# A change to a kernel

A Trainium2 kernel in raw Bass. Each change is traced through the code before it is run; then its result is given, and at the end why.

## The kernel

This version passes the check below. Parts that the changes do not touch are left out, as marked.

~~~python
from contextlib import ExitStack
import numpy as np
import concourse.bass as bass
from concourse import mybir
F32 = mybir.dt.float32
F32R = mybir.dt.float32r
BF16 = mybir.dt.bfloat16
U8 = mybir.dt.uint8
I32 = mybir.dt.int32
I16 = mybir.dt.int16
ALU = mybir.AluOpType
ACT = mybir.ActivationFunctionType
AX = mybir.AxisListType
P = 128
LN_EPS = 1e-5
BIG = 2.0 ** 100
FAR = 2.0 ** 17
class Step:
    def __init__(self, ctx, nc, name, by=1):
        self.sem, self.by, self.count, self.waited = ctx.enter_context(nc.semaphore(name)), by, 0, {}
    def did(self, instruction):
        instruction.then_inc(self.sem, self.by)
        self.count += self.by
def need(engine, step, count=None):
    count = step.count if count is None else count
    if count > step.waited.get(engine, 0):
        engine.wait_ge(step.sem, count)
        step.waited[engine] = count
class Queue:
    def __init__(self, engine):
        self.engine, self.kept = engine, []
    def _keep(self, call, args, kwargs):
        entry = Entry(call, args, kwargs)
        self.kept.append(entry)
        return entry
    def matmul(self, *args, **kwargs):
        return self._keep(self.engine.matmul, args, kwargs)
    def transpose(self, *args, **kwargs):
        return self._keep(self.engine.transpose, args, kwargs)
    def wait_ge(self, *args):
        return self._keep(self.engine.wait_ge, args, {})
    def write(self, masked):
        for entry in self.kept:
            kwargs = dict(entry.kwargs)
            unmasked = kwargs.pop("unmasked", {})
            if not masked:
                if unmasked is None:
                    continue
                kwargs.update(unmasked)
            instruction = entry.call(*entry.args, **kwargs)
            for sem, by in entry.raised:
                instruction.then_inc(sem, by)
class Entry:
    def __init__(self, call, args, kwargs):
        self.call, self.args, self.kwargs, self.raised = call, args, kwargs, []
    def then_inc(self, sem, by):
        self.raised.append((sem, by))
def build(nc, x, ctxT, pad, pad_c_in, mask, maskT, WqT_in, WkT_in, WvT_in, WoT_in, bo, wgT_in, W1, b1T_in, W2, b2, out):
    pe, dve, act, pool, sp = nc.tensor, nc.vector, nc.scalar, nc.gpsimd, nc.sync
    NB, L, E = x.shape
    NE, _, F = W1.shape
    D = 16
    H = E // D
    TT = L // P
    KC = E // P
    NT = NB * TT
    HALF = 4 * D
    MQ = H * HALF // P
    MF = F // P
    OQ = 4
    OS = P // OQ
    SCALE = 1.0 / float(np.sqrt(D))
    TS = 256
    TOP = 2
    REGION = NT * P + TS
    EXTRA = (TOP * NT * P - NE) // TS
    NTILE = NE + EXTRA
    MORE = NT * P // TS - 1
    assert TT == 2 and KC == 2 and H == 16 and MQ == 8
    x_d = x.rearrange("n (t p) e -> n p t e", p=P)
    c_d = ctxT.rearrange("n (k p) l -> n p k l", p=P)
    m_d = mask.rearrange("n (t p) k -> n p t k", p=P)
    mT_d = maskT.rearrange("n (t p) q -> n p t q", p=P)
    out_d = out.rearrange("n (t p) e -> p (n t) e", p=P)
    lists = nc.dram_tensor("lists", [NE * REGION, E], F32, kind="Internal").ap()
    results = nc.dram_tensor("results", [NTILE * TS, E], F32, kind="Internal").ap()
    top = ExitStack()
    with top:
        def step(name, by=1):
            return Step(top, nc, name, by)
        def sb(ctx, name, shape, dt=F32):
            return ctx.enter_context(nc.sbuf_tensor(name, shape, dt))
        ident = sb(top, "ident", [P, P])
        x2 = sb(top, "x2", [P, NT, E])
        b1T = sb(top, "b1T", [P, NE * MF])
        less = sb(top, "less", [P, NE, NE])
        base = sb(top, "base", [P, NE])
        place = sb(top, "place", [P, NT, NE])
        chosen = sb(top, "chosen", [P, NT, NE], BF16)
        weight = sb(top, "weight", [P, NT, NE])
        run = sb(top, "run", [P, NE], BF16)
        onesb = sb(top, "onesb", [P, P], BF16)
        zero = sb(top, "zero", [P, TS // P, E])
        w1_in = [sb(top, "w1_in0", [P, KC, F])]
        w2_in = [sb(top, "w2_in0", [P, MF, E])]
        A = ExitStack()
        bank = [A.enter_context(nc.psum_tensor(f"bank{i}", [P, 512], F32)) for i in range(8)]
        s1_bank, s2_bank, pv_bank = bank[0:2], bank[2:4], bank[4]
        MISC = (5, 6, 7)
        WqT = [sb(A, f"WqT{i}", [P, KC, E], F32R) for i in range(2)]
        WkT = [sb(A, f"WkT{i}", [P, KC, E], F32R) for i in range(2)]
        WvT = [sb(A, f"WvT{i}", [P, KC, E], F32R) for i in range(2)]
        WoT = [sb(A, f"WoT{i}", [P, KC, E], F32R) for i in range(2)]
        WgT = sb(A, "WgT", [P, KC, NE])
        bo_b = sb(A, "bo_b", [P, E])
        padB = sb(A, "padB", [P, NT])
        padR = sb(A, "padR", [P, NB, L], BF16)
        identb = sb(A, "identb", [P, P], BF16)
        before = sb(A, "before", [P, P], BF16)
# ... lines 120 to 123 left out
        nbig = sb(A, "nbig", [P, 1])
        xin = [sb(A, f"xin{i}", [P, TT, E]) for i in range(2)]
        cin = [sb(A, f"cin{i}", [P, KC, L]) for i in range(2)]
        min_ = [sb(A, f"min{i}", [P, 2, TT, L], U8) for i in range(2)]
        stats = [sb(A, f"stats{i}", [P, TT, 6]) for i in range(2)]
        mv = [sb(A, f"mv{i}", [P, TT, 2]) for i in range(2)]
        ve = [sb(A, f"ve{i}", [P, TT]) for i in range(2)]
        rstd = [sb(A, f"rstd{i}", [P, TT]) for i in range(2)]
        free_ = sb(A, "free_", [P, TT])
        nanb = sb(A, "nanb", [P, NT])
        Bq = [sb(A, f"Bq{i}", [P, TT, L], BF16) for i in range(3)]
        Bk = [sb(A, f"Bk{i}", [P, TT, L], BF16) for i in range(3)]
        Q = [sb(A, f"Q{i}", [P, MQ, L], F32R) for i in range(3)]
        K = [sb(A, f"K{i}", [P, MQ, L], F32R) for i in range(3)]
        V = [sb(A, f"V{i}", [P, TT, H, OS]) for i in range(3)]
        any_mask = sb(A, "any_mask", [P, 1], I32)
        first = ExitStack()
        Wst = sb(first, "Wst", [P, 4, KC, E])
        pad_c = sb(first, "pad_c", [P, NT], U8)
        pad_r = sb(first, "pad_r", [P, NB, L], U8)
        masks_in = sb(first, "masks_in", [P, NB * L * L // P], U8)
        least = sb(first, "least", [P, 2])
        open_ = sb(first, "open_", [P, 1], BF16)
        rows16 = sb(first, "rows16", [P, D])
        rowsm = sb(first, "rowsm", [P, 1])
        ld_w = step("ld_w", 16)
        ld_x = [step(f"ld_x{i}", 16) for i in range(2)]
        ld_c = [step(f"ld_c{i}", 16) for i in range(2)]
        ld_m = [step(f"ld_m{i}", 16) for i in range(2)]
        ld_w1 = [step(f"ld_w1{i}", 16) for i in range(2)]
        ld_w2 = [step(f"ld_w2{i}", 16) for i in range(2)]
        st_list = [step(f"st_list{i}", 16) for i in range(2)]
        st_zero = step("st_zero", 16)
        ld_masks = step("ld_masks", 16)
        pe_flag, dve_flag = step("pe_flag"), step("dve_flag")
        pool_c = step("pool_c")
        dve_c = step("dve_c")
        pe_misc, act_misc, dve_misc = step("pe_misc"), step("act_misc"), step("dve_misc")
        act_bq, dve_bk, dve_lo = step("act_bq"), step("dve_bk"), step("dve_lo")
        pe_s1, dve_max = step("pe_s1"), step("dve_max")
        pe_s2, act_exp = step("pe_s2"), step("act_exp")
        pe_pv, dve_ot = step("pe_pv"), step("dve_ot")
        dve_ln, pool_ln, pool_x2 = step("dve_ln"), step("pool_ln"), step("pool_x2")
        dve_gate, act_gate = step("dve_gate"), step("act_gate")
        for i, w in enumerate((WkT_in, WqT_in, WvT_in, WoT_in)):
            ld_w.did(act.dma_start(Wst[:, i], w.rearrange("(k p) f -> p k f", p=P)))
        ld_w.did(act.dma_start(WgT[:], wgT_in.rearrange("(k p) e -> p k e", p=P)))
        ld_w.did(act.dma_start(b1T[:], b1T_in))
        ld_w.did(act.dma_start(bo_b[:], bo.rearrange("(o e) -> o e", o=1).to_broadcast([P, E])))
        ld_w.did(act.dma_start(pad_c[:], pad_c_in))
        ld_w.did(act.dma_start(pad_r[:].rearrange("p n l -> p (n l)"), pad.rearrange("(o n) l -> o (n l)", o=1)
                               .to_broadcast([P, NB * L])))
        made = {}
        def load(n):
            need(sp, dve_ln)
            need(sp, pool_ln)
            need(sp, pool_x2)
            need(sp, act_misc)
            need(sp, dve_lo)
            need(sp, act_bq)
            need(sp, dve_bk)
            ld_c[n % 2].did(sp.dma_start(cin[n % 2][:], c_d[n]))
            ld_x[n % 2].did(sp.dma_start(xin[n % 2][:], x_d[n]))
            ld_m[n % 2].did(sp.dma_start(min_[n % 2][:, 0], m_d[n]))
            ld_m[n % 2].did(sp.dma_start(min_[n % 2][:, 1], mT_d[n]))
        load(0)
        ld_masks.did(sp.dma_start(masks_in[:], mask.rearrange("n q k -> (n q k)").rearrange("(p f) -> p f", p=P)))
        load(1)
        pool_c.did(pool.memset(ident[:], 0.0))
        pool_c.did(pool.memset(half[:], -0.5))
        pool_c.did(pool.memset(nbig[:], -BIG))
        pool_c.did(pool.memset(less[:], 1.0))
        pool_c.did(pool.memset(before[:], 1.0))
        pool_c.did(pool.memset(onesb[:], 1.0))
        pool_c.did(pool.memset(run[:], 0.0))
        pool_c.did(pool.memset(zero[:], 0.0))
        for e in range(NE):
            pool_c.did(pool.memset(base[:, e:e + 1], float(e * REGION)))
        need(pool, pool_c)
        pool_c.did(pool.affine_select(out=ident[:], in_=ident[:], compare_op=ALU.not_equal, fill=1.0, base=0,
                                      pattern=[[-1, P]], channel_multiplier=1))
        pool_c.did(pool.affine_select(out=less[:], in_=less[:], compare_op=ALU.is_gt, fill=0.0, base=0,
                                      pattern=[[1, NE], [-1, NE]], channel_multiplier=0))
        pool_c.did(pool.affine_select(out=before[:], in_=before[:], compare_op=ALU.is_gt, fill=0.0, base=0,
                                      pattern=[[1, P]], channel_multiplier=-1))
        for i in range(3):
            pool_c.did(pool.memset(V[i][:, :, :, D:], 0.0))
        need(pool, pool_c)
        for i in range(3):
            pool_c.did(pool.memset(V[i][:, :, :, D:D + 1], 1.0))
        need(sp, pool_c)
        for e in range(NE):
            st_zero.did(sp.dma_start(lists[e * REGION:e * REGION + TS, :].rearrange("(t p) e -> p t e", p=P), zero[:]))
        ld_w1[0].did(sp.dma_start(w1_in[0][:], W1[0].rearrange("(k p) f -> p k f", p=P)))
        ld_w2[0].did(sp.dma_start(w2_in[0][:], W2[0].rearrange("(m p) d -> p m d", p=P)))
        need(dve, pool_c)
        i4 = ident[:].rearrange("p (a c d) -> p a c d", c=4, d=D)
        dve_c.did(dve.tensor_reduce(rows16[:], ident[:].rearrange("p (a h) -> p h a", h=D), AX.X, ALU.add))
        dve_c.did(dve.tensor_reduce(rowsm[:], i4[:, :, 0:2, :].rearrange("p a c d -> p a (c d)"), AX.XY, ALU.add))
        dve_c.did(dve.tensor_copy(identb[:], ident[:]))
        need(dve, dve_c)
        dve_c.did(dve.tensor_scalar(sel[:], rows16[:].rearrange("p (h o) -> p h o", o=1).to_broadcast([P, H, P]),
                                    rowsm[:], None, ALU.mult))
        features = ident[:].rearrange("p (s o d) -> p s o d", o=1, d=D).to_broadcast([P, P // D, 2, D])
        for part in range(2):
            for other in range(2):
                for rows_ in (pick_q[part][:, :, other::2, :], pick_k[part][:, :, 2 * other:2 * other + 2, :]):
                    dve_c.did(dve.tensor_scalar(rows_, features, float(part == other), None, ALU.mult))
        need(dve, ld_masks)
        need(dve, ld_w)
        dve_flag.did(dve.tensor_reduce(least[:, 0:1], masks_in[:].bitcast(I16), AX.X, ALU.min))
        dve_flag.did(dve.tensor_reduce(least[:, 1:2], pad_c[:], AX.X, ALU.min))
        need(dve, dve_flag)
        dve_flag.did(dve.scalar_tensor_tensor(open_[:], least[:, 0:1], 257.0, least[:, 1:2], ALU.is_ge, ALU.mult))
        need(pe, dve_flag)
        need(pe, pool_c)
        pe_flag.did(pe.matmul(bank[MISC[0]][:, 0:1], onesb[:], open_[:], start=True, stop=True))
        need(dve, pe_flag)
        dve_flag.did(dve.tensor_scalar(any_mask[:], bank[MISC[0]][:, 0:1], float(P), None, ALU.is_lt))
        need(pe, dve_flag)
        hidden_keys = pe.value_load(any_mask[0:1, 0:1], min_val=0, max_val=1)
        pe = Queue(nc.tensor)
        readers = {b: () for b in MISC}
        turns, given = list(MISC), []
        def take():
            if not turns:
                turns.append(given.pop(0))
            b = turns.pop(0)
            for stage, count in readers[b]:
                need(pe, stage, count)
            return b
        def claim():
            while not turns:
                yield
            return take()
        def give(b):
            readers[b] = ((act_misc, act_misc.count), (dve_misc, dve_misc.count))
            given.append(b)
        def parts(src, hi, lo):
            act_misc.did(act.activation(hi, src, ACT.Copy))
            need(dve, act_misc)
            dve_misc.did(dve.tensor_tensor(lo, src, hi.bitcast(F32), ALU.subtract))
        need(act, ld_w)
        need(dve, ld_w)
        need(pe, pool_c)
        need(pe, dve_c)
        for i, w in enumerate((WkT, WqT, WvT, WoT)):
            parts(Wst[:, i], w[0][:], w[1][:])
        need(pe, act_misc)
        need(pe, dve_misc)
        dve_misc.did(dve.tensor_scalar(padB[:], pad_c[:], BIG, None, ALU.mult))
        dve_misc.did(dve.tensor_scalar(padR[:], pad_r[:], BIG, -2.0 * BIG, ALU.mult, ALU.add))
        weights_done = dve_misc.count
        first.close()
        for engine in (act, dve, pool):
            need(engine, pe_misc)
            need(engine, dve_misc)
            need(engine, dve_c)
        xn = sb(A, "xn", [P, TT, E])
        xT = [sb(A, f"xT{i}", [P, KC, L], F32R) for i in range(2)]
        cT = [sb(A, f"cT{i}", [P, KC, L], F32R) for i in range(2)]
        flat = [[sb(A, f"flat{w}{i}", [P, KC, L], F32R) for i in range(2)] for w in range(2)]
        nmax = [sb(A, f"nmax{i}", [P, H, TT]) for i in range(2)]
        mrep = sb(A, "mrep", [P, TT, 2, 4, H])
        mT = [sb(A, f"mT{i}", [P, L], F32R) for i in range(2)]
        prob = [sb(A, f"prob{i}", [P, TT, L]) for i in range(3)]
        OT = [[sb(A, f"OT{i}{q}", [P, L]) for q in range(H // OQ)] for i in range(2)]
        rden = sb(A, "rden", [P, H])
        ao = sb(A, "ao", [P, TT, E])
        aT = [sb(A, f"aT{i}", [P, KC, L], F32R) for i in range(2)]
        x2n = [sb(A, f"x2n{i}", [P, TT, E]) for i in range(2)]
        yT = sb(A, "yT", [P, KC, L])
        lg = sb(A, "lg", [P, TT, NE])
        mx = sb(A, "mx", [P, TT])
        sm = sb(A, "sm", [P, TT])
        gate = sb(A, "gate", [P, TT, NE])
        larger = sb(A, "larger", [P, TT, NE, NE])
        equal = sb(A, "equal", [P, TT, NE, NE])
        rank = sb(A, "rank", [P, TT, NE])
        off = sb(A, "off", [P, TT, NE])
        ends = sb(A, "ends", [P, 2, TT])
        rows = [sb(A, f"rows{i}", [P, 2, TT], I32) for i in range(2)]
        pool_c.did(pool.memset(mrep[:], 0.0))
        def wait_made(tag):
            while tag not in made:
                yield
            for stage, count in made[tag]:
                need(pe, stage, count)
        read = {}
        def turn_rows(source, src, tag, dst):
            while source not in made:
                yield
            b = yield from claim()
            yield from wait_made(source)
            for kc in range(KC):
                for t in range(TT):
                    i = pe.transpose(bank[b][:, kc * L + t * P:kc * L + t * P + P], src[:, t, kc * P:(kc + 1) * P],
                                     ident[:])
            pe_misc.did(i)
            here = read[source] = pe_misc.count
            yield
            need(act, pe_misc, here)
            need(dve, pe_misc, here)
            v = bank[b][:].rearrange("p (k l) -> p k l", k=KC)
            if len(dst) == 2:
                parts(v, dst[0][:], dst[1][:])
            else:
                act_misc.did(act.activation(dst[0][:], v, ACT.Copy))
            give(b)
            here = ((act_misc, act_misc.count), (dve_misc, dve_misc.count))
            yield
            made[tag] = here
        def split_ctx(n):
            need(act, ld_c[n % 2])
            need(act, pe_misc, read.get(("c", n - 1), 0))
            act_misc.did(act.activation(cT[0][:], cin[n % 2][:], ACT.Copy))
            need(dve, ld_c[n % 2])
            need(dve, act_misc)
            dve_lo.did(dve.tensor_tensor(cT[1][:], cin[n % 2][:], cT[0][:].bitcast(F32), ALU.subtract))
            here = ((act_misc, act_misc.count), (dve_lo, dve_lo.count))
            yield
            made["c", n] = here
        def product(o, lhs, rhs):
            terms = [(lhs[a], rhs[c], kc) for kc in range(KC) for a, c in ((0, 0), (0, 1), (1, 0))]
            for j, (l, r, kc) in enumerate(terms):
                i = pe.matmul(o, l(kc), r(kc), start=(j == 0), stop=(j == len(terms) - 1))
            return i
        def norm(n, which, src, dst, last_read):
            need(dve, pool_ln)
            for t in range(TT):
                dve_ln.did(dve.bn_stats(stats[which][:, t], src[:, t]))
            yield
            need(dve, dve_ln)
            for t in range(TT):
                dve_ln.did(dve.bn_aggr(mv[which][:, t], stats[which][:, t]))
            need(pool, dve_ln)
            pool_ln.did(pool.tensor_scalar(ve[which][:], mv[which][:, :, 1], LN_EPS, None, ALU.add))
            need(pool, pool_ln)
            pool_ln.did(pool.tensor_tensor(rstd[which][:], ve[which][:], half[:], ALU.pow))
            here = pool_ln.count
            yield
            yield
            need(dve, pool_ln, here)
            need(dve, pe_misc, read.get(last_read, 0))
            for t in range(TT):
                dve_ln.did(dve.tensor_scalar(dst[:, t], src[:, t], mv[which][:, t, 0:1], rstd[which][:, t:t + 1],
                                             ALU.subtract, ALU.mult))
            here = ((dve_ln, dve_ln.count),)
            yield
            made[("xn", "x2n")[which], n] = here
        def norm1(n):
            need(dve, ld_x[n % 2])
            need(pool, ld_x[n % 2])
            need(pool, ld_w)
            for t in range(TT):
                pool_x2.did(pool.tensor_tensor(x2[:, n * TT + t], xin[n % 2][:, t], bo_b[:], ALU.add))
            yield from norm(n, 0, xin[n % 2], xn, ("xn", n - 1))
        def masks(n):
            need(act, ld_m[n % 2])
            need(act, dve_misc, weights_done)
            need(act, pe_s1, max(n - 2, 0) * H)
            for t in range(TT):
                act_bq.did(act.activation(Bq[n % 3][:, t], min_[n % 2][:, 0, t], ACT.Identity, bias=nbig[:],
                                          scale=padB[:, n * TT + t:n * TT + t + 1]))
            here = act_bq.count
            yield
            need(dve, ld_m[n % 2])
            need(dve, pe_s2, max(n - 2, 0) * H)
            dve_bk.did(dve.scalar_tensor_tensor(
                Bk[n % 3][:], min_[n % 2][:, 1], BIG, padR[:, n:n + 1].to_broadcast([P, TT, L]), ALU.mult, ALU.add))
            yield
            need(dve, act_bq, here)
            need(dve, dve_misc)
            dve_misc.did(dve.tensor_reduce(free_[:], Bq[n % 3][:], AX.X, ALU.max))
            need(dve, dve_misc)
            dve_misc.did(dve.tensor_scalar(free_[:], free_[:], 0.0, None, ALU.is_ge))
            yield
            need(dve, dve_misc)
            dve_misc.did(dve.reciprocal(free_[:], free_[:]))
            yield
            need(dve, dve_misc)
            dve_misc.did(dve.tensor_tensor(nanb[:, n * TT:(n + 1) * TT], free_[:], free_[:], ALU.subtract))
        def project(n, which, w, src):
            tag = (("x", "c")[which], n)
            while tag not in made:
                yield
            b = yield from claim()
            yield from wait_made(tag)
            for m in range(KC):
                i = product(bank[b][:, m * L:(m + 1) * L],
                            [lambda kc, m=m, q=q: w[q][:, kc, m * P:(m + 1) * P] for q in range(2)],
                            [lambda kc, q=q: src[q][:, kc, :] for q in range(2)])
            pe_misc.did(i)
            here = pe_misc.count
            yield
            need(act, pe_misc, here)
            need(dve, pe_misc, here)
            parts(bank[b][:].rearrange("p (k l) -> p k l", k=KC), flat[which][0][:], flat[which][1][:])
            give(b)
            here = ((act_misc, act_misc.count), (dve_misc, dve_misc.count))
            yield
            made[("q", "k")[which], n] = here
        def heads_rows(n, which, pick, m0, dst):
            tag = (("q", "k")[which], n)
            while tag not in made:
                yield
            b = yield from claim()
            yield from wait_made(tag)
            for m in range(m0, m0 + 2):
                chunk, s = divmod(2 * m, P // D)
                for part in range(2):
                    i = pe.matmul(bank[b][:, (m - m0) * L:(m - m0 + 1) * L], pick[part][:, s:s + 2].rearrange(
                        "p s c d -> p (s c d)"), flat[which][part][:, chunk, :], start=(part == 0), stop=(part == 1))
            pe_misc.did(i)
            here = pe_misc.count
            yield
            need(act, pe_misc, here)
            need(act, pe_s2, max(n - 2, 0) * H)
            act_misc.did(act.activation(dst[n % 3][:, m0:m0 + 2].rearrange("p m l -> p (m l)"), bank[b][:], ACT.Copy))
            give(b)
            ready[n] = ((act_misc, act_misc.count), (act_bq, act_bq.count))
        def values(n):
            b = yield from claim()
            for t in range(TT):
                i = product(bank[b][:, t * E:(t + 1) * E],
                            [lambda kc, t=t, q=q: cT[q][:, kc, t * P:(t + 1) * P] for q in range(2)],
                            [lambda kc, q=q: WvT[q][:, kc, :] for q in range(2)])
            pe_misc.did(i)
            here = pe_misc.count
            read["c", n] = here
            yield
            need(act, pe_misc, here)
            need(act, pool_c)
            need(act, pe_pv, max(n - 2, 0) * H)
            act_misc.did(act.activation(V[n % 3][:, :, :, 0:D],
                                        bank[b][:].rearrange("p (t h d) -> p t h d", t=TT, d=D), ACT.Copy))
            give(b)
            made["V", n] = ((act_misc, act_misc.count),)
        ready, maxima = {}, {}
        def max_rows(n):
            nm = nmax[n % 2][:].rearrange("p h (t o) -> p t o h", o=1).to_broadcast([P, TT, 2, H])
            hi, lo = mrep[:, :, :, 0, :], mrep[:, :, :, 1, :]
            need(dve, dve_max, (n + 1) * H)
            need(dve, pe_misc, read.get(("mrep", n - 1), 0))
            need(dve, pool_c)
            dve_misc.did(dve.tensor_copy(hi.bitcast(F32R), nm))
            need(dve, dve_misc)
            dve_misc.did(dve.tensor_tensor(lo.bitcast(F32R), nm, hi, ALU.subtract))
            written = dve_misc.count
            yield
            b = yield from claim()
            need(pe, dve_misc, written)
            for t in range(TT):
                i = pe.transpose(bank[b][:, t * P:(t + 1) * P], mrep[:, t].rearrange("p a c h -> p (a c h)"), ident[:])
            pe_misc.did(i)
            here = read["mrep", n] = pe_misc.count
            yield
            need(act, pe_misc, here)
            need(act, pe_s2, max(n - 1, 0) * H)
            act_misc.did(act.activation(mT[n % 2][:], bank[b][:, 0:L], ACT.Copy))
            give(b)
            maxima[n] = act_misc.count
        def head(g):
            n, h = divmod(g, H)
            return n, h, slice((h % 2) * HALF, (h % 2 + 1) * HALF), h // 2
        def scores_for_max(g):
            n, h, r, m = head(g)
            b = s1_bank[g % 2]
            for stage, count in ready[n]:
                need(pe, stage, count)
            need(pe, dve_max, max(g - 1, 0))
            pe.matmul(b[:], identb[:], Bq[n % 3][:].rearrange("p t l -> p (t l)"), start=True, stop=False,
                      unmasked=None)
            for t in range(TT):
                i = pe.matmul(b[:, t * L:(t + 1) * L], Q[n % 3][r, m, t * P:(t + 1) * P], K[n % 3][r, m, :],
                              start=False, stop=(t == TT - 1), unmasked=dict(start=True, stop=True))
            pe_s1.did(i)
        def take_max(g):
            n, h, _, _ = head(g)
            need(dve, pe_s1, g + 1)
            if h == 0:
                need(dve, dve_misc)
            dve_max.did(dve.tensor_reduce(nmax[n % 2][:, h, :], s1_bank[g % 2][:].rearrange("p (t k) -> p t k", t=TT),
                                          AX.X, ALU.max, negate=True))
        def scores(g):
            n, h, r, m = head(g)
# ... lines 510 to 522 left out
        def exponentials(g):
            need(act, pe_s2, g + 1)
            need(act, pe_pv, max(g - 2, 0))
            act_exp.did(act.activation(prob[g % 3][:].rearrange("p t l -> p (t l)"), s2_bank[g % 2][:], ACT.Exp,
                                       scale=SCALE))
# ... lines 528 to 540 left out
        def copy_out(g):
            n, h, _, _ = head(g)
            need(dve, pe_pv, g + 1)
            need(dve, pe_misc, read.get(("OT", n - 2), 0))
            dve_ot.did(dve.tensor_copy(OT[n % 2][h // OQ][:], pv_bank[:, 0:L]))
# ... lines 546 to 570 left out
        def output(n):
# ... lines 572 to 574 left out
            b = yield from claim()
            yield from wait_made(("a", n))
            for t in range(TT):
                i = product(bank[b][:, t * E:(t + 1) * E],
# ... lines 579 to 592 left out
        def route(n):
            while ("y", n) not in made:
                yield
            b = yield from claim()
            yield from wait_made(("y", n))
            for t in range(TT):
                for kc in range(KC):
# ... lines 600 to 607 left out
            def over(v):
                return v.rearrange("p (t o) -> p t o", o=1).to_broadcast([P, TT, NE])
# ... lines 610 to 633 left out
            dve_gate.did(dve.tensor_tensor(equal[:], equal[:], less[:].rearrange("p (o e) j -> p o e j", o=1)
                                           .to_broadcast(shape), ALU.mult))
            need(dve, dve_gate)
            dve_gate.did(dve.tensor_tensor(larger[:], larger[:], equal[:], ALU.add))
            need(dve, dve_gate)
            dve_gate.did(dve.tensor_reduce(rank[:], larger[:], AX.X, ALU.add))
            need(dve, dve_gate)
            T = slice(n * TT, (n + 1) * TT)
            dve_gate.did(dve.tensor_scalar(chosen[:, T], rank[:], float(TOP), None, ALU.is_lt))
            here = dve_gate.count
            yield
            yield
            yield
            b = yield from claim()
            need(pe, dve_gate, here)
            for t in range(TT):
                terms = [(before, chosen[:, n * TT + t])] + [(onesb, chosen[:, n * TT + u]) for u in range(t)]
                terms.append((onesb, run[:]))
                for k, (m, c) in enumerate(terms):
                    i = pe.matmul(bank[b][:, t * NE:(t + 1) * NE], m[:], c, start=(k == 0), stop=(k == len(terms) - 1))
            pe_misc.did(i)
            here = pe_misc.count
            need(dve, dve_gate)
            dve_gate.did(dve.tensor_tensor(weight[:, T], chosen[:, T], lg[:], ALU.mult))
            yield
            need(dve, pe_misc, here)
            dve_misc.did(dve.tensor_tensor(place[:, T], bank[b][:, 0:TT * NE].rearrange("p (t e) -> p t e", e=NE),
                                           base[:].rearrange("p (o e) -> p o e", o=1).to_broadcast([P, TT, NE]),
                                           ALU.add))
            give(b)
# ... lines 664 to 667 left out
            need(dve, dve_misc)
            dve_gate.did(dve.scalar_tensor_tensor(off[:], chosen[:, T], -FAR, place[:, T], ALU.mult, ALU.add))
            need(dve, dve_gate)
            dve_gate.did(dve.tensor_reduce(ends[:, 0], off[:], AX.X, ALU.min))
            need(dve, dve_gate)
            dve_gate.did(dve.tensor_tensor(off[:], chosen[:, T], place[:, T], ALU.mult))
            need(dve, dve_gate)
            dve_gate.did(dve.tensor_reduce(ends[:, 1], off[:], AX.X, ALU.max))
            need(dve, dve_gate)
            need(dve, st_list[n % 2])
            dve_gate.did(dve.tensor_scalar(rows[n % 2][:, 0], ends[:, 0], FAR, None, ALU.add))
            dve_gate.did(dve.tensor_copy(rows[n % 2][:, 1], ends[:, 1]))
            yield
            yield
            need(pool, dve_gate)
            need(pool, dve_ln)
            need(pool, st_zero)
            for t in range(TT):
                for k in range(TOP):
                    if t or k:
                        yield
                    st_list[n % 2].did(pool.indirect_dma_start(
                        out=lists, out_offset=bass.IndirectOffsetOnAxis(ap=rows[n % 2][:, k, t:t + 1], axis=0),
                        in_=x2n[n % 2][:, t], in_offset=None))
        LAG2, LAGV = 19, 20
        starts = {}
        def at(g, piece):
            starts.setdefault(g, []).append(piece)
        for n in range(NB):
            g0 = (n - 1) * H
            if n >= 2:
                at(g0 - 8, lambda n=n: iter([load(n)]))
            at(g0 - 2, lambda n=n: norm1(n))
            at(g0 + 0, lambda n=n: split_ctx(n))
            at(g0 + 1, lambda n=n: masks(n))
            at(g0 + 2, lambda n=n: project(n, 1, WkT, cT))
            for k, g in enumerate((2, 4, 6, 6)):
                at(g0 + g, lambda n=n, k=k: heads_rows(n, 1, pick_k, 2 * k, K))
            at(g0 + 3, lambda n=n: turn_rows(("xn", n), xn, ("x", n), xT))
            at(g0 + 5, lambda n=n: project(n, 0, WqT, xT))
            for k, g in enumerate((8, 8, 11, 13)):
                at(g0 + g, lambda n=n, k=k: heads_rows(n, 0, pick_q, 2 * k, Q))
            at(g0 + 15, lambda n=n: values(n))
            at((n + 1) * H, lambda n=n: max_rows(n))
            g1 = n * H + H - 1 + LAGV + 1
            at(g1 + 0, lambda n=n: divide(n, 0))
            at(g1 + 0, lambda n=n: divide(n, 1))
            at(g1 + 3, lambda n=n: turn_rows(("ao", n), ao, ("a", n), aT))
            at(g1 + 5, lambda n=n: output(n))
            at(g1 + 12, lambda n=n: turn_rows(("x2n", n), x2n[n % 2], ("y", n), [yT]))
            at(g1 + 13, lambda n=n: route(n))
        NG = NB * H
        going = []
        for g in range(min(starts), max(starts) + 2 * H):
            turns += given
            given.clear()
# ... lines 724 to 736 left out
            for piece in starts.get(g, []):
                p = piece()
                if next(p, "end") != "end":
                    going.append(p)
        assert not going
        with nc.tensor.If(hidden_keys):
            pe.write(masked=True)
        with nc.tensor.Else():
            pe.write(masked=False)
        pe = nc.tensor
        A.close()
        for engine in (sp, act, dve, pe, pool):
            for stage in (act_bq, dve_bk, dve_lo, pe_misc, dve_misc, act_misc, pe_pv, pe_s2, act_exp, dve_ln, dve_gate, dve_ot, pool_ln,
                          pool_x2):
                need(engine, stage)
        w1_in.append(sb(top, "w1_in1", [P, KC, F]))
        w2_in.append(sb(top, "w2_in1", [P, MF, E]))
        W1p = [[sb(top, f"W1p{i}{q}", [P, KC, F], F32R) for q in range(2)] for i in range(2)]
        W2p = [[sb(top, f"W2p{i}{q}", [P, MF, E], F32R) for q in range(2)] for i in range(2)]
        b2_in = [sb(top, f"b2_in{i}", [P, E]) for i in range(4)]
        b1c = [sb(top, f"b1c{i}", [P, MF]) for i in range(3)]
        xg = [sb(top, f"xg{i}", [P, TS // P, E]) for i in range(2)]
        xgT = [[sb(top, f"xgT{i}{q}", [P, KC, TS], F32R) for q in range(2)] for i in range(2)]
        hf = [sb(top, f"hf{i}", [P, 2, TS]) for i in range(2)]
        hp = [[sb(top, f"hp{i}{q}", [P, MF, TS], F32R) for q in range(2)] for i in range(2)]
        y = [sb(top, f"y{i}", [P, TS // P, E]) for i in range(2)]
        x_bank = [top.enter_context(nc.psum_tensor("x_bank", [P, 512], F32))]
        h_bank = [top.enter_context(nc.psum_tensor(f"h_bank{i}", [P, 2, TS], F32)) for i in range(4)]
        y_bank = [top.enter_context(nc.psum_tensor(f"y_bank{i}", [P, TS // P, E], F32)) for i in range(2)]
        n_bank = top.enter_context(nc.psum_tensor("n_bank", [P, NE], F32))
        count = sb(top, "count", [P, NE])
# ... lines 768 to 806 left out
            def row(v, shape):
                return v.rearrange("p (o e) -> p o e", o=1).to_broadcast(shape)
            def col(v, shape):
                return v.rearrange("p (e o) -> p e o", o=1).to_broadcast(shape)
# ... lines 811 to 990 left out
        def bias1(i):
            if i < NE:
                return b1T[:, i * MF:(i + 1) * MF]
            e = dve.value_load(table[0:1, 1, i - NE:i - NE + 1], min_val=0, max_val=NE - 1)
            need(dve, act_h, (i - 2) * MF)
            need(dve, act_b1)
            dve_b1.did(dve.tensor_copy(b1c[i % 3][:], b1T[:, bass.ds(e * MF, MF)]))
            return b1c[i % 3][:]
# ... lines 999 to 1012 left out
        def gelu(i, pair, bias):
            need(act, pe_h, i * (MF // 2) + pair + 1)
            need(act, dve_h, max(dve_h.count - 1, 0))
            need(act, act_hi, max(act_hi.count - 1, 0))
            need(act, dve_b1, max(i - NE + 1, 0))
            for u in range(2):
                m = 2 * pair + u
                act_h.did(act.activation(hf[pair % 2][:, u], h_bank[pair][:, u], ACT.Gelu, bias=bias[:, m:m + 1]))
        def hidden_parts(i, pair):
            k = i % 2
            c = slice(2 * pair, 2 * pair + 2)
            need(act, act_h)
            need(act, pe_y)
            act_hi.did(act.activation(hp[k][0][:, c], hf[pair % 2][:], ACT.Copy))
            need(dve, act_hi)
            dve_h.did(dve.tensor_tensor(hp[k][1][:, c], hf[pair % 2][:], hp[k][0][:, c].bitcast(F32), ALU.subtract))
        def outputs(i, t):
            k = i % 2
            need(pe, dve_h, h_done[i])
            need(pe, dve_w2, 2 * (i + 1))
            need(pe, dve_y)
            terms = [(m, a, c) for m in range(MF) for a, c in ((0, 0), (0, 1), (1, 0))]
            for j, (m, a, c) in enumerate(terms):
                ins = pe.matmul(y_bank[k][:, t, :], hp[k][a][:, m, t * P:(t + 1) * P], W2p[k][c][:, m, :],
                                start=(j == 0), stop=(j == len(terms) - 1))
            if t == TS // P - 1:
                pe_y.did(ins)
        def store(i):
            k = i % 2
            need(dve, pe_y, i + 1)
            need(dve, ld_b2[i % 4])
            need(dve, st_y)
            for t in range(TS // P):
                dve_y.did(dve.tensor_tensor(y[k][:, t], y_bank[k][:, t], b2_in[i % 4][:], ALU.add))
            need(sp, dve_y)
            st_y.did(sp.dma_start(results[i * TS:(i + 1) * TS, :].rearrange("(t p) e -> p t e", p=P), y[k][:]))
# ... lines 1049 to 1053 left out
        for j, which in ((0, 0), (0, 1), (1, 0)):
# ... lines 1055 to 1090 left out
        def gather(T):
            need(pool, dve_o)
            for k in range(TOP):
                ld_r[T % 4].did(pool.indirect_dma_start(
                    out=got[k][T % 4][:], out_offset=None, in_=results,
                    in_offset=bass.IndirectOffsetOnAxis(ap=index[:, k, T:T + 1], axis=0)))
# ... lines 1097 to 1110 left out
def kernel(x, ctx_1024, mask_BxS2_bf1, mask_BxSxS2_bf1, L0_xattn_Wq, L0_xattn_Wk, L0_xattn_Wv, L0_xattn_Wo,
# ... lines 1112 to 1122 left out
    for name, a in named.items():
# ... lines 1124 to 1127 left out
        args[name] = nc.dram_tensor(f"in_{name}", a.shape, mybir.dt.from_np(a.dtype), kind="ExternalInput").ap()
    out = nc.dram_tensor("out_0", np.shape(x), F32, kind="ExternalOutput").ap()
# ... lines 1130 to 1133 left out
~~~

## The check

Each version is built for the chip and then run in the instruction-level simulator with its race detector on. The run must end, and the outputs must be finite and agree with the reference within bounds. A version can fail by a data race, a semaphore race, a deadlock, NaN or inf, wrong values, a read of memory that it has not written, or a refusal by the build. The simulator fills memory that was never written with NaN and refuses most reads of bytes that still belong to an earlier tile.

## Change 1, to the kernel above

~~~diff
--- before.py
+++ after.py
@@ -137,15 +137,16 @@
         K = [sb(A, f"K{i}", [P, MQ, L], F32R) for i in range(3)]
         V = [sb(A, f"V{i}", [P, TT, H, OS]) for i in range(3)]
         any_mask = sb(A, "any_mask", [P, 1], I32)
-        first = ExitStack()
-        Wst = sb(first, "Wst", [P, 4, KC, E])
-        pad_c = sb(first, "pad_c", [P, NT], U8)
-        pad_r = sb(first, "pad_r", [P, NB, L], U8)
-        masks_in = sb(first, "masks_in", [P, NB * L * L // P], U8)
-        least = sb(first, "least", [P, 2])
-        open_ = sb(first, "open_", [P, 1], BF16)
-        rows16 = sb(first, "rows16", [P, D])
-        rowsm = sb(first, "rowsm", [P, 1])
+        Wst = w1_in[0][:].rearrange("p k f -> p (k f)").rearrange("p (w k e) -> p w k e", w=4, k=KC)
+        start_bytes = w2_in[0][:].rearrange("p m e -> p (m e)").bitcast(U8)
+        pad_c = sb(A, "pad_c", [P, NT], U8)
+        masks_in = start_bytes[:, 0:NB * L * L // P]
+        pad_r = start_bytes[:, NB * L * L // P:NB * L * L // P + NB * L]
+        least = sb(A, "least", [P, 2])
+        open_ = sb(A, "open_", [P, 1], BF16)
+        rows16 = sb(A, "rows16", [P, D])
+        rowsm = sb(A, "rowsm", [P, 1])
+        mrep = sb(A, "mrep", [P, TT, 2, 4, H])
         ld_w = step("ld_w", 16)
         ld_x = [step(f"ld_x{i}", 16) for i in range(2)]
         ld_c = [step(f"ld_c{i}", 16) for i in range(2)]
@@ -155,6 +156,7 @@
         st_list = [step(f"st_list{i}", 16) for i in range(2)]
         st_zero = step("st_zero", 16)
         ld_masks = step("ld_masks", 16)
+        ld_p = [step(f"ld_p{i}", 16) for i in range(3)]
         pe_flag, dve_flag = step("pe_flag"), step("dve_flag")
         pool_c = step("pool_c")
         dve_c = step("dve_c")
@@ -165,14 +167,16 @@
         pe_pv, dve_ot = step("pe_pv"), step("dve_ot")
         dve_ln, pool_ln, pool_x2 = step("dve_ln"), step("pool_ln"), step("pool_x2")
         dve_gate, act_gate = step("dve_gate"), step("act_gate")
-        for i, w in enumerate((WkT_in, WqT_in, WvT_in, WoT_in)):
-            ld_w.did(act.dma_start(Wst[:, i], w.rearrange("(k p) f -> p k f", p=P)))
+        for i, w in enumerate((WkT_in, WqT_in)):
+            ld_p[i].did(act.dma_start(Wst[:, i], w.rearrange("(k p) f -> p k f", p=P)))
+        ld_p[2].did(act.dma_start(pad_c[:], pad_c_in))
+        ld_w.did(act.dma_start(bo_b[:], bo.rearrange("(o e) -> o e", o=1).to_broadcast([P, E])))
+        ld_w.did(act.dma_start(pad_r, pad.rearrange("(o n) l -> o (n l)", o=1)
+                               .to_broadcast([P, NB * L])))
+        for i, w in enumerate((WvT_in, WoT_in)):
+            ld_w.did(act.dma_start(Wst[:, 2 + i], w.rearrange("(k p) f -> p k f", p=P)))
         ld_w.did(act.dma_start(WgT[:], wgT_in.rearrange("(k p) e -> p k e", p=P)))
         ld_w.did(act.dma_start(b1T[:], b1T_in))
-        ld_w.did(act.dma_start(bo_b[:], bo.rearrange("(o e) -> o e", o=1).to_broadcast([P, E])))
-        ld_w.did(act.dma_start(pad_c[:], pad_c_in))
-        ld_w.did(act.dma_start(pad_r[:].rearrange("p n l -> p (n l)"), pad.rearrange("(o n) l -> o (n l)", o=1)
-                               .to_broadcast([P, NB * L])))
         made = {}
         def load(n):
             need(sp, dve_ln)
@@ -187,21 +191,23 @@
             ld_m[n % 2].did(sp.dma_start(min_[n % 2][:, 0], m_d[n]))
             ld_m[n % 2].did(sp.dma_start(min_[n % 2][:, 1], mT_d[n]))
         load(0)
-        ld_masks.did(sp.dma_start(masks_in[:], mask.rearrange("n q k -> (n q k)").rearrange("(p f) -> p f", p=P)))
+        ld_masks.did(sp.dma_start(masks_in, mask.rearrange("n q k -> (n q k)").rearrange("(p f) -> p f", p=P)))
         load(1)
         pool_c.did(pool.memset(ident[:], 0.0))
+        pool_c.did(pool.memset(onesb[:], 1.0))
+        need(pool, pool_c)
+        pool_c.did(pool.affine_select(out=ident[:], in_=ident[:], compare_op=ALU.not_equal, fill=1.0, base=0,
+                                      pattern=[[-1, P]], channel_multiplier=1))
+        ident_done = pool_c.count
         pool_c.did(pool.memset(half[:], -0.5))
         pool_c.did(pool.memset(nbig[:], -BIG))
         pool_c.did(pool.memset(less[:], 1.0))
         pool_c.did(pool.memset(before[:], 1.0))
-        pool_c.did(pool.memset(onesb[:], 1.0))
         pool_c.did(pool.memset(run[:], 0.0))
         pool_c.did(pool.memset(zero[:], 0.0))
         for e in range(NE):
             pool_c.did(pool.memset(base[:, e:e + 1], float(e * REGION)))
         need(pool, pool_c)
-        pool_c.did(pool.affine_select(out=ident[:], in_=ident[:], compare_op=ALU.not_equal, fill=1.0, base=0,
-                                      pattern=[[-1, P]], channel_multiplier=1))
         pool_c.did(pool.affine_select(out=less[:], in_=less[:], compare_op=ALU.is_gt, fill=0.0, base=0,
                                       pattern=[[1, NE], [-1, NE]], channel_multiplier=0))
         pool_c.did(pool.affine_select(out=before[:], in_=before[:], compare_op=ALU.is_gt, fill=0.0, base=0,
@@ -211,12 +217,18 @@
         need(pool, pool_c)
         for i in range(3):
             pool_c.did(pool.memset(V[i][:, :, :, D:D + 1], 1.0))
-        need(sp, pool_c)
-        for e in range(NE):
-            st_zero.did(sp.dma_start(lists[e * REGION:e * REGION + TS, :].rearrange("(t p) e -> p t e", p=P), zero[:]))
-        ld_w1[0].did(sp.dma_start(w1_in[0][:], W1[0].rearrange("(k p) f -> p k f", p=P)))
-        ld_w2[0].did(sp.dma_start(w2_in[0][:], W2[0].rearrange("(m p) d -> p m d", p=P)))
-        need(dve, pool_c)
+        pool_c.did(pool.memset(mrep[:], 0.0))
+        def fill_lists():
+            need(sp, pool_c)
+            need(sp, dve_flag)
+            need(sp, act_misc)
+            need(sp, dve_misc)
+            for e in range(NE):
+                st_zero.did(sp.dma_start(lists[e * REGION:e * REGION + TS, :].rearrange("(t p) e -> p t e", p=P),
+                                         zero[:]))
+            ld_w1[0].did(sp.dma_start(w1_in[0][:], W1[0].rearrange("(k p) f -> p k f", p=P)))
+            ld_w2[0].did(sp.dma_start(w2_in[0][:], W2[0].rearrange("(m p) d -> p m d", p=P)))
+        need(dve, pool_c, ident_done)
         i4 = ident[:].rearrange("p (a c d) -> p a c d", c=4, d=D)
         dve_c.did(dve.tensor_reduce(rows16[:], ident[:].rearrange("p (a h) -> p h a", h=D), AX.X, ALU.add))
         dve_c.did(dve.tensor_reduce(rowsm[:], i4[:, :, 0:2, :].rearrange("p a c d -> p a (c d)"), AX.XY, ALU.add))
@@ -229,20 +241,6 @@
             for other in range(2):
                 for rows_ in (pick_q[part][:, :, other::2, :], pick_k[part][:, :, 2 * other:2 * other + 2, :]):
                     dve_c.did(dve.tensor_scalar(rows_, features, float(part == other), None, ALU.mult))
-        need(dve, ld_masks)
-        need(dve, ld_w)
-        dve_flag.did(dve.tensor_reduce(least[:, 0:1], masks_in[:].bitcast(I16), AX.X, ALU.min))
-        dve_flag.did(dve.tensor_reduce(least[:, 1:2], pad_c[:], AX.X, ALU.min))
-        need(dve, dve_flag)
-        dve_flag.did(dve.scalar_tensor_tensor(open_[:], least[:, 0:1], 257.0, least[:, 1:2], ALU.is_ge, ALU.mult))
-        need(pe, dve_flag)
-        need(pe, pool_c)
-        pe_flag.did(pe.matmul(bank[MISC[0]][:, 0:1], onesb[:], open_[:], start=True, stop=True))
-        need(dve, pe_flag)
-        dve_flag.did(dve.tensor_scalar(any_mask[:], bank[MISC[0]][:, 0:1], float(P), None, ALU.is_lt))
-        need(pe, dve_flag)
-        hidden_keys = pe.value_load(any_mask[0:1, 0:1], min_val=0, max_val=1)
-        pe = Queue(nc.tensor)
         readers = {b: () for b in MISC}
         turns, given = list(MISC), []
         def take():
@@ -263,28 +261,46 @@
             act_misc.did(act.activation(hi, src, ACT.Copy))
             need(dve, act_misc)
             dve_misc.did(dve.tensor_tensor(lo, src, hi.bitcast(F32), ALU.subtract))
-        need(act, ld_w)
-        need(dve, ld_w)
+        for i, w in enumerate((WkT, WqT)):
+            need(act, ld_p[i])
+            need(dve, ld_p[i])
+            parts(Wst[:, i], w[0][:], w[1][:])
+        parts_kq = ((act_misc, act_misc.count), (dve_misc, dve_misc.count))
+        need(dve, ld_masks)
+        need(dve, ld_p[2])
+        dve_flag.did(dve.tensor_reduce(least[:, 0:1], masks_in.bitcast(I16), AX.X, ALU.min))
+        dve_flag.did(dve.tensor_reduce(least[:, 1:2], pad_c[:], AX.X, ALU.min))
+        need(dve, dve_flag)
+        dve_flag.did(dve.scalar_tensor_tensor(open_[:], least[:, 0:1], 257.0, least[:, 1:2], ALU.is_ge, ALU.mult))
+        need(pe, dve_flag)
+        need(pe, pool_c, ident_done)
+        pe_flag.did(pe.matmul(bank[MISC[0]][:, 0:1], onesb[:], open_[:], start=True, stop=True))
+        need(dve, pe_flag)
+        dve_flag.did(dve.tensor_scalar(any_mask[:], bank[MISC[0]][:, 0:1], float(P), None, ALU.is_lt))
+        need(pe, dve_flag)
+        hidden_keys = pe.value_load(any_mask[0:1, 0:1], min_val=0, max_val=1)
+        pe = Queue(nc.tensor)
+        for stage, count in parts_kq:
+            need(pe, stage, count)
         need(pe, pool_c)
         need(pe, dve_c)
-        for i, w in enumerate((WkT, WqT, WvT, WoT)):
-            parts(Wst[:, i], w[0][:], w[1][:])
-        need(pe, act_misc)
-        need(pe, dve_misc)
         dve_misc.did(dve.tensor_scalar(padB[:], pad_c[:], BIG, None, ALU.mult))
-        dve_misc.did(dve.tensor_scalar(padR[:], pad_r[:], BIG, -2.0 * BIG, ALU.mult, ALU.add))
         weights_done = dve_misc.count
-        first.close()
-        for engine in (act, dve, pool):
-            need(engine, pe_misc)
-            need(engine, dve_misc)
-            need(engine, dve_c)
+        def more_weights():
+            need(dve, ld_w)
+            need(act, ld_w)
+            dve_misc.did(dve.tensor_scalar(padR[:].rearrange("p n l -> p (n l)"), pad_r, BIG, -2.0 * BIG, ALU.mult, ALU.add))
+            need(dve, dve_misc)
+            yield
+            for i, w in enumerate((WvT, WoT)):
+                parts(Wst[:, 2 + i], w[0][:], w[1][:])
+                yield
+            made["W"] = ((act_misc, act_misc.count), (dve_misc, dve_misc.count), (ld_w, ld_w.count))
         xn = sb(A, "xn", [P, TT, E])
         xT = [sb(A, f"xT{i}", [P, KC, L], F32R) for i in range(2)]
         cT = [sb(A, f"cT{i}", [P, KC, L], F32R) for i in range(2)]
         flat = [[sb(A, f"flat{w}{i}", [P, KC, L], F32R) for i in range(2)] for w in range(2)]
         nmax = [sb(A, f"nmax{i}", [P, H, TT]) for i in range(2)]
-        mrep = sb(A, "mrep", [P, TT, 2, 4, H])
         mT = [sb(A, f"mT{i}", [P, L], F32R) for i in range(2)]
         prob = [sb(A, f"prob{i}", [P, TT, L]) for i in range(3)]
         OT = [[sb(A, f"OT{i}{q}", [P, L]) for q in range(H // OQ)] for i in range(2)]
@@ -303,7 +319,6 @@
         off = sb(A, "off", [P, TT, NE])
         ends = sb(A, "ends", [P, 2, TT])
         rows = [sb(A, f"rows{i}", [P, 2, TT], I32) for i in range(2)]
-        pool_c.did(pool.memset(mrep[:], 0.0))
         def wait_made(tag):
             while tag not in made:
                 yield
@@ -380,6 +395,8 @@
             yield from norm(n, 0, xin[n % 2], xn, ("xn", n - 1))
         def masks(n):
             need(act, ld_m[n % 2])
+            need(act, pool_c)
+            need(dve, pool_c)
             need(act, dve_misc, weights_done)
             need(act, pe_s1, max(n - 2, 0) * H)
             for t in range(TT):
@@ -443,7 +460,10 @@
             give(b)
             ready[n] = ((act_misc, act_misc.count), (act_bq, act_bq.count))
         def values(n):
+            while "W" not in made:
+                yield
             b = yield from claim()
+            yield from wait_made("W")
             for t in range(TT):
                 i = product(bank[b][:, t * E:(t + 1) * E],
                             [lambda kc, t=t, q=q: cT[q][:, kc, t * P:(t + 1) * P] for q in range(2)],
@@ -693,6 +713,8 @@
         starts = {}
         def at(g, piece):
             starts.setdefault(g, []).append(piece)
+        at(-H - 2, more_weights)
+        at(-H // 2, lambda: iter([fill_lists()]))
         for n in range(NB):
             g0 = (n - 1) * H
             if n >= 2:
~~~

### Trace

1. The diff in order.
 - `Wst` becomes a view of `w1_in[0]`. `masks_in` and `pad_r` become byte views of `w2_in[0]`. `pad_c`, `least`, `open_`, `rows16` and `rowsm` move into `A`, `mrep` moves up in `A`, and `first` disappears.
 - Three semaphores `ld_p0..2` are added. The Wk, Wq and pad_c loads count on them, and the other ACT loads stay on `ld_w` in a new order.
 - On Pool, `ident` and `onesb` go first with `ident_done`, and the `mrep` memset moves up.
 - The zero fill and the `w1_in[0]`/`w2_in[0]` loads move into `fill_lists`, traced at g = -8.
 - The DVE start wait becomes `need(dve, pool_c, ident_done)`.
 - The Wk/Wq splits come before the flag block. `padR` and the Wv/Wo splits go to `more_weights`, traced from g = -18.
 - `first.close()` and its waits on act, dve and pool are removed.
 - `masks` gains two `pool_c` waits. `values` waits for `made["W"]`.

2. Shapes of the views. KC = 2 and L = E = 256. `gelu` uses `h_bank[pair]` over four banks with MF // 2 pairs, so MF = 8 and F = 1024. `w1_in[0]` then holds 2*1024 = 2048 floats per partition, and 4*2*256 = 2048, so e comes out as 256. `w2_in[0]` holds 8*256*4 = 8192 bytes. The masks take 512*NB bytes and the pads 256*NB bytes, which fit up to NB = 10. NB is not printed; for NB = 4 the use is 3072 bytes and for 8 it is 6144. The masks start at byte 0, so the I16 view is aligned as the Trainium skill's SBUF page asks. The two byte ranges are disjoint, so the SP and ACT loads do not meet.

3. Space. `Wst`, `masks_in` and `pad_r` leave the start-up scratch. The second group (`xT`, `cT`, `flat`, `prob`, `OT` and so on, above 40 KiB) was already the larger user of that space, and `mrep` was in it. The peak grows only by `pad_c`, `least`, `open_`, `rows16` and `rowsm`, a few hundred bytes at most. No sum is needed.

4. Is `ident_done` a count that another increment can meet? Pool raises 1 for `ident`, 2 for `onesb`, waits for 2, and `affine_select` raises 3. The next memset, `half`, raises 4. The GPSIMD page says the cores may run ahead, but each core takes the instructions in order and an instruction completes only after all eight. The memset of `half` therefore cannot complete before the select. Value 3 means that `ident` and `onesb` are ready. DVE reads only `ident` next, and the flag matmul reads `onesb` and `open_`. This closes.

5. Other Pool constants. `half`, `less` and `before` are written before the second `need(pool, pool_c)`, so Pool's selects and the later `ALU.pow` are covered. ACT reads `nbig` in `masks`, where the new `need(act, pool_c)` stands before it. DVE reads `less`, `base` and `run` in `route`, traced much later than the new `need(dve, pool_c)`. The queued PE has `need(pe, pool_c)` with the full count, the `mrep` and `V` memsets included. `max_rows` also holds its own `need(dve, pool_c)`.

6. First splits. `ld_p[0]` and `ld_p[1]` carry one DMA each, so 16 means landed. ACT waits for it, writes `w[0]`, then DVE waits for `act_misc` and the load and writes `w[1]`. `act_misc` reaches 2 and `dve_misc` 2. `parts_kq` holds these, and the queued PE waits for them before `project` can read `WkT`. `Queue` is a fresh key in `waited`, and those waits are emitted. `take` uses the name `pe` late, when it is the Queue.

7. The flag block. DVE waits for `ld_masks` and `ld_p[2]`, reduces twice, waits, and writes `open_`. PE waits for that, the matmul goes to bank 5, DVE reads it after `pe_flag`, and PE waits for `dve_flag` before `value_load`. The first claim of bank 5 follows on PE after this wait, so no bank conflict exists.

8. `padB` is written by DVE after `ld_p[2]` was waited for, making `dve_misc` 3 = `weights_done`. ACT waits for this count in `masks`. `padR` is written at g = -18 after `need(dve, ld_w)`, with `need(dve, dve_misc)` right behind it. `masks(0)` reads it at g = -15, so the same-engine read after write has its wait.

9. `ld_w` now covers `bo_b`, `pad_r`, Wv, Wo, `WgT` and `b1T`. All are issued before any wait for it, and each waiter takes the total. `norm1` has `need(pool, ld_w)` for `bo_b`. ACT and DVE wait in `more_weights`, which covers `b1T` later. Could PE read `WgT` in `route` without a wait? `made["W"]` contains `(ld_w, ld_w.count)`, and `values(0)` at g = -1 emits it long before `route(0)` at 49. The printed part of `output` has no wait for `WoT`, yet the same PE wait in `values(0)` covers both splits.

10. Does `fill_lists` overwrite staging data still in use? `more_weights` runs at -18 (`padR`), -17 (Wv), -16 (Wo) and -15 (tag), provided pieces advance once per g; the advancing lines are left out. `-H // 2` is -8, giving a margin of seven trips. SP then waits for `dve_flag` (mask reads), `act_misc` and `dve_misc` (every Wst and `pad_r` read). Each reader had itself waited for the load it read, so write after write on those bytes is ordered too. `zero` is covered by `need(sp, pool_c)`.

11. Could those SP waits form a cycle? The counts are those traced by g = -8. They depend on PE, ACT, DVE and Pool work traced earlier and on `load(0)` and the masks load, which SP issued before. `load(2)` comes at g = 8, after the fill. The scatter in `route` waits for `st_zero`, traced already. PE's branch waits only for the flag. No instruction ahead of the fill needs it.

12. The removed waits after `first.close()`. They protected reused bytes and gave ACT its `pool_c` order. No bytes are reused now before `A.close()`, and the `pool_c` order is restored in `masks`. `sel`, `identb` and the picks keep `need(pe, dve_c)`. Divide, scores and other partly hidden pieces are not guessed at.

13. The small tiles now die at `A.close()`. `dve_c` and `dve_flag` are absent from that stage list. Every engine there waits for the last `dve_misc`, raised by DVE after those operations, and the VectorE queue is strict FIFO by the Trainium skill's TensorE page. PE's read of `open_` precedes DVE's `pe_flag` wait. This closes as well.

14. Weighing. No fault was found. The riskiest access is the SP load of `W1[0]` and `W2[0]` over the staging views; `need(sp, dve_flag)`, `need(sp, act_misc)` and `need(sp, dve_misc)` at g = -8 close it. Remaining doubt lies in the unseen advancing lines. The forecast is that the version passes.

Verdict before the run: it passes the check (chance of passing: 89 in 100).

### Result

The version passed the check.

## Why change 1 passed

A near version failed with a data race:

~~~text
RaceCondition: Single-core race (core 0)
READ(nbig) without proper synchronization with prior op WRITE(nbig) which is Pool instruction #10, but this READ is only synchronized with Pool instructions through #8.
Prior Instruction I-74 :  PL Memset out=[dt.float32@nbig_set:[[1, 128], [1, 1]]] mode=Const constant=4051697664  update:S[pool_c]++1
Current Instruction I-178 : ACT Activation wait:S[dve_misc]>=3 out=[dt.bfloat16@Bq0_set:[[512, 128], [1, 256]]] in=[dt.uint8@min0_set:[[1024, 128], [1, 256]], dt.float32@nbig_set:[[1, 128], [1, 1]], dt.float32@padB_set:[[16, 128], [1, 1]], 0] func=ActivationFunctionType.Identity  update:S[act_bq]++1
~~~

From that version to this one:

~~~diff
--- before.py
+++ after.py
@@ -296,5 +296,5 @@
                 parts(Wst[:, 2 + i], w[0][:], w[1][:])
                 yield
-            made["W"] = ((act_misc, act_misc.count), (dve_misc, dve_misc.count))
+            made["W"] = ((act_misc, act_misc.count), (dve_misc, dve_misc.count), (ld_w, ld_w.count))
         xn = sb(A, "xn", [P, TT, E])
         xT = [sb(A, f"xT{i}", [P, KC, L], F32R) for i in range(2)]
@@ -396,4 +396,6 @@
         def masks(n):
             need(act, ld_m[n % 2])
+            need(act, pool_c)
+            need(dve, pool_c)
             need(act, dve_misc, weights_done)
             need(act, pe_s1, max(n - 2, 0) * H)
~~~

The easiest place to break is ACT's first read of `nbig` in `masks`. The diff replaces DVE's start wait `need(dve, pool_c)` by `need(dve, pool_c, ident_done)`. Pool raises `pool_c` to 1 for `ident`, 2 for `onesb` and 3 for the select. `half` makes it 4 and `nbig` 5, so a wait for 3 does not cover `nbig`.

In the kernel before the change, ACT's waits on `dve_misc` carried DVE's full `pool_c` wait with them. In the near version ACT still waits `S[dve_misc]>=3`: two splits plus `padB`. That chain now reaches only the select. The message says the same: `nbig` is written by Pool instruction #10 and the read is synchronized only through #8, the two after it being `half` and `nbig`.

The passing version adds `need(act, pool_c)` in `masks`, traced after every start-up memset, so ACT waits for `nbig` directly. The rule, from the message, is that a read of what another engine wrote needs a wait chain that reaches that write.

The other two differing additions are not named by the message. `need(dve, pool_c)` has a like wait in `max_rows`. The `ld_w` entry in `made["W"]` likely repeats an order already carried by `act_misc`, since ACT waits for `ld_w` before the Wv split; neither was run alone.

On a chip. No chip run of this version is shown, and a pass in the simulator leaves that open.

The trace in hindsight. The forecast was right. Step 5 decided it: it names `nbig` as ACT's operand and closes it with `need(act, pool_c)`. Step 4's count of 3 for `ident_done` agrees with the message's #8.

Step 12 is incomplete in one sentence and false in another. "gave ACT its `pool_c` order" is true of the old waits, which carried DVE's full `pool_c` wait, but it omits why the order was lost: DVE's wait was narrowed to `ident_done`, and the near version still has ACT waiting for `dve_misc` at 3. "No bytes are reused now before `A.close()`" is false: `fill_lists` loads `W1[0]` and `W2[0]` over the staging views before it, which step 10 shows ordered.

Step 8 is slightly off: `masks(0)` starts at g = -15, but its read of `padR` stands after the first `yield`, so it is traced at a later trip; the order holds all the same. Step 10 rested on left-out advancing lines. The pass settles that doubt in the simulator. Step 14 ranks the staging overwrite as riskiest, while the near run failed at `nbig`. The message's `padB` row of 16 gives NB = 8, so step 2's 6144 bytes applies.

To carry over. When a full-count wait on one engine is narrowed to an earlier count, list what other engines obtained through that engine's later increments, and check that each operand written after the new count still has a wait on its reader.
